# A change to a kernel

A Trainium2 kernel in raw Bass. Each change is traced through the code before it is run; then its result is given, and at the end why.

## The inputs

From the reference program:

~~~python
kernel_name = 'mk_xattn_ffn_d1_seqx_r4_4895b5'
~~~

The reference program's inputs, by name, type and shape:

~~~text
x: float32 [16, 112, 512]
ctx_2048: float32 [16, 375, 512]
mask_1xSxS2_ff0: float32 [1, 112, 375]
L0_xattn_Wq: float32 [512, 2048]
L0_xattn_bq: float32 [2048]
L0_xattn_Wk: float32 [512, 512]
L0_xattn_bk: float32 [512]
L0_xattn_Wv: float32 [512, 512]
L0_xattn_bv: float32 [512]
L0_xattn_Wo: float32 [2048, 512]
L0_xattn_qn_w: float32 [128]
L0_xattn_kn_w: float32 [128]
L0_ffn_router_w: float32 [512, 8]
L0_ffn_gate_w: float32 [8, 512, 512]
L0_ffn_up_w: float32 [8, 512, 512]
L0_ffn_down_w: float32 [8, 512, 512]
L0_ffn_shared_gate_w: float32 [512, 512]
L0_ffn_shared_up_w: float32 [512, 512]
L0_ffn_shared_down_w: float32 [512, 512]
~~~

## The kernel

This version passes the check below. Parts that the changes do not touch are left out, as marked.

~~~python
from contextlib import ExitStack
import numpy as np
import concourse.bass as bass
from concourse import mybir
F32 = mybir.dt.float32
F32R = mybir.dt.float32r
BF16 = mybir.dt.bfloat16
I32 = mybir.dt.int32
U32 = mybir.dt.uint32
ALU = mybir.AluOpType
ACT = mybir.ActivationFunctionType
AX_X = mybir.AxisListType.X
B, S, H = 16, 112, 512
SE = 375
NH, NKV, HD = 16, 4, 128
G = NH // NKV
KC = H // 128
KT = 3
TK = SE // KT
SE_EVEN = SE + SE % 2
LN_EPS, RMS_EPS = 1e-5, 1e-6
TOK = B * S
NT = TOK // 128
F = 512
# ... lines 25 to 32 stand in the diff
def wait_apart(eng, passed, sem, value):
    eng.wait_ge(sem, value)
    eng.sem_inc(passed, 1)
def xattn_ffn_kernel(nc, x, ctxT, mask, wq, bq_rows, wk, bk_rows, wv, bv_cols, qn_col, kn_col, wo,
                     router, expert_w, shared_w, out):
    with ExitStack() as outer:
        def sb(name, shape, dt=F32, into=outer):
            return into.enter_context(nc.sbuf_tensor(name, shape, dt))
        def psum(name, shape, dt=F32):
# ... lines 42 to 59 stand in the diff
        qws = a_sb("qws", [128, 1])
        mask_sb = a_sb("mask_sb", [S, SE])
        ctx_raw = a_sb("ctx_raw", [128, KC, SE])
        ctx_part = [a_sb(f"ctx_{n}", [128, KC, SE], F32R) for n in ("hi", "lo")]
        x_sb = a_sb("x_sb", [S, H])
# ... lines 65 to 71 stand in the diff
        o_sb = a_sb("o_sb", [128, G * S])
        with ExitStack() as early:
            stage = [sb(f"stage{i}", [128, PIECE], F32, early) for i in range(2)]
# ... lines 75 to 138 stand in the diff
        q_ss, q_ms, q_rs = (small[0:S, 12 + 4 * i:16 + 4 * i] for i in range(3))
        k_ss, k_ms, k_rs = (small[0:TK, 24 + 4 * i:28 + 4 * i] for i in range(3))
        top, neg_top, total, inv_total = (small[0:S, 36 + 4 * i:40 + 4 * i] for i in range(4))
        score_ps = [psum(f"score_ps{i}", [128, 512]) for i in range(2)]
        qv_ps = psum("qv_ps", [128, 512])
        k_ps = psum("k_ps", [128, 512])
        turn_ps = psum("turn_ps", [128, 512])
        pT_ps = [psum(f"pT_ps{i}", [128, 512]) for i in range(2)]
        o_ps = psum("o_ps", [128, 512])
        stage_loaded = [sem(f"stage_loaded{i}") for i in range(2)]
# ... lines 149 to 154 left out
        ln_stats, ln_step, ln_rsqrt, x_normed, x_turned, xT_hi, xT_lo = (
            sem(n) for n in ("ln_stats", "ln_step", "ln_rsqrt", "x_normed", "x_turned", "xT_hi", "xT_lo"))
        q_proj, q_biased, q_squared, q_mean, q_rsqrt, q_normed, q_turned, qT_hi, qT_lo = (
            sem(n) for n in ("q_proj", "q_biased", "q_squared", "q_mean", "q_rsqrt", "q_normed", "q_turned", "qT_hi", "qT_lo"))
        k_proj, k_biased, k_squared, k_mean, k_rsqrt, k_normed, k_turned, kT_hi, kT_lo = (
            sem(n) for n in ("k_proj", "k_biased", "k_squared", "k_mean", "k_rsqrt", "k_normed", "k_turned", "kT_hi", "kT_lo"))
        v_proj, v_hi, v_lo = sem("v_proj"), sem("v_hi"), sem("v_lo")
        scored, masked, negated, exped, inverted, p_normed, p_turned, pT_hi, pT_lo, pv_done, o_made = (
            sem(n) for n in ("scored", "masked", "negated", "exped", "inverted", "p_normed", "p_turned",
                             "pT_hi", "pT_lo", "pv_done", "o_made"))
# ... lines 165 to 176 stand in the diff
        xs_made = sem("xs_made")
# ... lines 178 to 188 stand in the diff
        V_TILE = {0: 0, 1: 1, 3: 2}
        V_BEFORE = {0: 0, 1: 1, 2: 2, 3: 2}
        def piece_part(j, which):
# ... lines 192 to 215 left out
        def steps(eng, n, step):
            pairs = (n - 2) // 2 if n % 2 == 0 else (n - 3) // 2
            for i in range(2):
                step(i, i, i == 0, False)
            with eng.Fori(1, pairs) as pair:
                for p in range(2):
                    step(2 * pair + p, p, False, False)
            for i in range(2 * pairs, n):
                step(i, i % 2, False, i == n - 1)
        def through(i, p, each=16):
            return (each // 2) * (i - p) + each
        def column(t, i):
            return t[:, bass.ds(i, 1)]
        def layer(t, i):
            return t[:, bass.ds(i, 1), :].rearrange("p a n -> p (a n)")
        def rows(t, i):
            return t[bass.ds(i * 128, 128), :]
        def later_sp(sp):
            for c in range(4):
                if c >= 2:
# ... lines 236 to 260 stand in the diff
                if not first:
                    wait(sp, h2_turned, i - 1)
# ... lines 263 to 324 stand in the diff
                nc.scalar.copy(wide_part[0][:, c, :], wo_stage[c % 2][:]).then_inc(wo_hi, 1)
            def tile(i, p, first, last):
                act.wait_ge(at_loaded, 16 * (i + 1))
                if not first:
                    wait(act, projected, i - 1)
                nc.scalar.copy(at_part[p][0][:], at_raw[:]).then_inc(at_hi, 1)
                if not first:
                    copy_hT(i - 1)
            def copy_hT(i):
                act.wait_ge(h_turned, i + 1)
# ... lines 335 to 350 stand in the diff
                nc.scalar.activation(gate_sb[:], score_ps[0][:], ACT.Silu).then_inc(silued, 1)
                if not last:
                    hT_high(i + 1)
                act.wait_ge(mid_turned, i + 1)
                nc.scalar.copy(mT_part[0][:].rearrange("p c n -> p (c n)"), pT_ps[0][:]).then_inc(mT_hi, 1)
            steps(act, NT, shared)
            def block_turned(j):
                act.wait_ge(e_turned, j + 1)
                nc.scalar.copy(blockT[:].rearrange("p c n -> p (c n)"), turn_ps[:]).then_inc(eT_copied, 1)
# ... lines 360 to 367 stand in the diff
                nc.scalar.copy(emidT[:].rearrange("p c n -> p (c n)"), pT_ps[0][:]).then_inc(e_midT, 1)
            steps(act, SLOTS, block)
        def later_dve(dve):
            for c in range(4):
                dve.wait_ge(wo_hi, c + 1)
                nc.vector.tensor_tensor(wide_part[1][:, c, :], wo_stage[c % 2][:], wide_part[0][:, c, :].bitcast(F32),
                                        ALU.subtract).then_inc(wo_lo, 1)
# ... lines 375 to 379 left out
            def tile(i, p, first, last):
                if not last:
                    low(i + 1, 1 - p)
                dve.wait_ge(projected, i + 1)
                dve.wait_ge(xin_loaded, 16 * (i + 1))
                nc.vector.tensor_tensor(x1[p][:], score_ps[p][:], x_in[:], ALU.add).then_inc(x_added, 1)
                dve.wait_ge(x_added, i + 1)
                nc.vector.bn_stats(bn128, x1[p][:]).then_inc(b_step, 1)
                wait_apart(dve, dve_passed, b_step, 2 * i + 1)
# ... lines 389 to 463 stand in the diff
            def shared(i, p, first, last):
                dve.wait_ge(placed, 1)
                dve.wait_ge(h_loaded[p], through(i, p))
                if not first:
                    wait(dve, xs_stored[p], through(i - 2, p))
                nc.vector.tensor_copy(place_now[p][:], column(place_i, i)).then_inc(now_copied, 1)
                nc.vector.tensor_scalar(xs_out[p][:], h_in[p][:], column(score, i), None, ALU.mult).then_inc(xs_made, 1)
                dve.wait_ge(upped, i + 1)
                dve.wait_ge(silued, i + 1)
                wait(dve, mid_turned, i)
                nc.vector.tensor_tensor(mid_sb[:], score_ps[1][:], gate_sb[:], ALU.mult).then_inc(mid_made, 1)
                if not last:
                    hT_low(i + 1)
                if not first:
                    add_shared(i - 1)
                dve.wait_ge(mT_hi, i + 1)
                nc.vector.tensor_tensor(mT_part[1][:].rearrange("p c n -> p (c n)"), pT_ps[0][:],
# ... lines 481 to 515 stand in the diff
            pe.wait_ge(tables, 6)
            def tile(i, p, first, last):
                pe.wait_ge(at_lo, i + 1)
                if not first:
                    wait(pe, x_added, i - 1)
                for h in range(NH):
                    ins = products(pe, score_ps[p][:], [a[:, h, :] for a in at_part[p]],
# ... lines 523 to 548 stand in the diff
                for c in range(KC):
# ... lines 550 to 562 stand in the diff
            def shared(i, p, first, last):
                pe.wait_ge(hT_lo, i + 1)
                wait(pe, mid_made, i)
                for n, done in ((0, gated), (1, upped)):
                    for c in range(KC):
# ... lines 568 to 573 stand in the diff
                    shared_down(i - 1)
                pe.wait_ge(mid_made, i + 1)
                wait(pe, mT_lo, i)
                for c in range(FC):
                    ins = nc.tensor.transpose(pT_ps[0][:, c * 128:(c + 1) * 128], mid_sb[:, c * 128:(c + 1) * 128], ident[:])
# ... lines 579 to 617 stand in the diff
            sp.dma_start(ctx_raw[:], ctxT[0]).then_inc(ctx_loaded, 16)
            for j in range(len(pieces)):
                if j >= 2:
                    sp.wait_ge(w_lo, j - 1)
                dst = stage[j % 2][:] if pieces[j][1] is not None else stage[j % 2][:].rearrange("p (c n) -> p c n", c=KC)
                sp.dma_start(dst, piece_source(j)).then_inc(stage_loaded[j % 2], 16)
                if j == 1:
                    sp.dma_start(x_sb[:], x[0]).then_inc(x_loaded, 16)
                    for dst, src in ((bk_sb, bk_rows), (bq_sb, bq_rows), (bv_sb, bv_cols), (qw_sb, qn_col), (kw_sb, kn_col)):
# ... lines 627 to 653 left out
        def _(pool):
# ... lines 655 to 660 left out
            nc.gpsimd.affine_select(out=ident[:], in_=ident[:], compare_op=ALU.not_equal, fill=1.0, base=0,
                                    pattern=[[-1, 128]], channel_multiplier=1).then_inc(ident_made, 1)
# ... lines 663 to 683 left out
        def _(act):
# ... lines 685 to 732 left out
            def attended(attend, s, g):
# ... lines 734 to 959 left out
~~~

## The check

Each version is built for the chip and then run in the instruction-level simulator with its race detector on. The run must end, and the outputs must be finite and agree with the reference within bounds. A version can fail by a data race, a semaphore race, a deadlock, NaN or inf, wrong values, a read of memory that it has not written, or a refusal by the build. The simulator fills memory that was never written with NaN and refuses most reads of bytes that still belong to an earlier tile. The race detector takes semaphore waits and drains, with what follows from them, as order. Queue order serves between TensorE's matmuls and transposes, except in the row-tile case below; on another engine it does not order a compute instruction's write after an earlier compute instruction's read, whatever the distance. It also counts as data races, when nothing orders them, two engines on one PSUM bank and 32-partition quadrant, reads included; two matmuls from different row tiles of one tiling mode into one bank and quadrant; and two Pool instructions in which different Q7 cores both read or both write the same 16 partitions, the cores being counted from each operand's start partition. A wait on an engine's compute instruction covers its earlier compute instructions. Most reads of SBUF or PSUM bytes last written under another tensor's name are refused, padding included.

## Change 1, to the kernel above

~~~diff
--- before.py
+++ after.py
@@ -25,8 +25,11 @@
 FC = F // 128
 E = 8
 SLOTS = (TOK - E) // 128 + E
+HELD_FIRST, EARLY = 3, 1
 PIECE = 2048
 LOWEST = -3.0e38
+def held_at(e):
+    return (e + HELD_FIRST) % E
 def wait(eng, sem, value):
     if not isinstance(value, int) or value > 0:
         eng.wait_ge(sem, value)
@@ -42,18 +45,54 @@
             return outer.enter_context(nc.psum_tensor(name, shape, dt))
         def sem(name):
             return outer.enter_context(nc.semaphore(name))
-        wq_part = [sb(f"wq_{n}", [128, KC, NH * HD], F32R) for n in ("hi", "lo")]
-        wide_part = wq_part
         small = sb("small", [128, 64])
         ident = sb("ident", [128, 128])
         minus_half = sb("minus_half", [128, 4])
+        a_small = ExitStack()
+        bk_sb = sb("bk_sb", [TK, NKV * HD], F32, a_small)
+        squares = sb("squares", [128, G * HD], BF16, a_small)
+        a_small.close()
+        router_sb = sb("router_sb", [128, KC, E])
+        below = sb("below", [128, 128], BF16)
+        ones = sb("ones", [128, 128], BF16)
+        iota_e = sb("iota_e", [128, NT, E])
+        slot_row = sb("slot_row", [128, SLOTS])
+        chosen_b = sb("chosen_b", [128, NT, E], BF16)
+        seen_b = sb("seen_b", [128, NT + 1, E], BF16)
+        logits = sb("logits", [128, NT, E])
+        best = sb("best", [128, NT])
+        spare = sb("spare", [128, NT, E])
+        lowest_at = sb("lowest_at", [128, NT])
+        count_i = sb("count_i", [128, 3, E], I32)
+        padded = sb("padded", [128, E])
+        start = sb("start", [128, E + 1])
+        place = sb("place", [128, NT])
+        place_i = sb("place_i", [128, NT], I32)
+        place_now = [sb(f"place_now{i}", [128, 1], I32) for i in range(2)]
+        owner = sb("owner", [128, 2, SLOTS])
+        owner_i = sb("owner_i", [128, SLOTS], I32)
+        held_i = sb("held_i", [128, SLOTS], I32)
+        score = sb("score", [128, NT])
+        c_phase = ExitStack()
+        expert_sb = sb("expert_sb", [128, E, 3, KC, F], F32, c_phase)
+        block_in = sb("block_in", [128, H], F32, c_phase)
+        blockT = sb("blockT", [128, KC, 128], F32, c_phase)
+        emid_sb = sb("emid_sb", [128, F], F32, c_phase)
+        emidT = sb("emidT", [128, FC, 128], F32, c_phase)
+        y_out = sb("y_out", [128, H], F32, c_phase)
+        c_phase.close()
+        d_phase = ExitStack()
+        gathered = sb("gathered", [128, NT, H], F32, d_phase)
+        base = sb("base", [128, NT, H], F32, d_phase)
+        d_phase.close()
+        wq_part = [sb(f"wq_{n}", [128, KC, NH * HD], F32R) for n in ("hi", "lo")]
+        wide_part = wq_part
         a_phase = ExitStack()
         def a_sb(name, shape, dt=F32):
             return sb(name, shape, dt, a_phase)
         wk_part = [a_sb(f"wk_{n}", [128, KC, NKV * HD], F32R) for n in ("hi", "lo")]
         wv_part = [a_sb(f"wv_{n}", [128, KC, NKV * HD], F32R) for n in ("hi", "lo")]
         bq_sb = a_sb("bq_sb", [S, NH * HD])
-        bk_sb = a_sb("bk_sb", [TK, NKV * HD])
         bv_sb = a_sb("bv_sb", [128, NKV])
         qw_sb = a_sb("qw_sb", [128, 1])
         kw_sb = a_sb("kw_sb", [128, 1])
@@ -65,7 +104,6 @@
         xT_part = [a_sb(f"xT_{n}", [128, KC, S], F32R) for n in ("hi", "lo")]
         q_sb = a_sb("q_sb", [S, G * HD])
         k_sb = a_sb("k_sb", [TK, NKV * HD])
-        squares = a_sb("squares", [128, G * HD], BF16)
         kT_part = [[a_sb(f"kT_{n}{p}", [128, NKV, SE_EVEN], F32R) for n in ("hi", "lo")] for p in range(2)]
         v_part = [[a_sb(f"v_{n}{p}", [TK, KT, NKV * HD], F32R) for n in ("hi", "lo")] for p in range(2)]
         qT_part = [a_sb(f"qT_{n}", [128, G * S], F32R) for n in ("hi", "lo")]
@@ -75,64 +113,34 @@
         probs = a_sb("probs", [S, G, SE])
         pT_part = [a_sb(f"pT_{n}", [TK, KT, G * S], F32R) for n in ("hi", "lo")]
         a_phase.close()
-        shared_raw = sb("shared_raw", [128, 3, KC * F])
-        acc = sb("acc", [128, NT, H])
-        router_sb = sb("router_sb", [128, KC, E])
-        below = sb("below", [128, 128], BF16)
-        ones = sb("ones", [128, 128], BF16)
-        iota_e = sb("iota_e", [128, E])
-        slot_row = sb("slot_row", [128, SLOTS])
-        chosen = sb("chosen", [128, NT, E])
-        chosen_b = sb("chosen_b", [128, E], BF16)
-        seen_b = sb("seen_b", [128, E], BF16)
-        best = sb("best", [128, NT])
-        best8 = sb("best8", [128, 8])
-        best_at = sb("best_at", [128, 8], U32)
-        best_f = sb("best_f", [128, 1])
-        logits = sb("logits", [128, E])
-        rank = sb("rank", [128, NT])
-        rank_now = sb("rank_now", [128, 1])
-        chosen_now = sb("chosen_now", [128, E])
-        spare = sb("spare", [128, E])
-        count_i = sb("count_i", [128, 3, E], I32)
-        padded = sb("padded", [128, E])
-        start = sb("start", [128, E + 1])
-        places = sb("places", [128, NT, E])
-        place = sb("place", [128, NT])
-        place_i = sb("place_i", [128, NT], I32)
-        place_now = [sb(f"place_now{i}", [128, 1], I32) for i in range(2)]
-        owner = sb("owner", [128, 2, SLOTS])
-        owner_i = sb("owner_i", [128, SLOTS], I32)
-        score = sb("score", [128, NT])
-        zeros = sb("zeros", [128, H])
         b_phase = ExitStack()
-        wo_stage = [sb(f"wo_stage{i}", [128, PIECE], F32, b_phase) for i in range(2)]
-        at_raw = sb("at_raw", [128, NH, 128], F32, b_phase)
-        at_part = [[sb(f"at_{n}{p}", [128, NH, 128], F32R, b_phase) for n in ("hi", "lo")] for p in range(2)]
         x_in = sb("x_in", [128, H], F32, b_phase)
         x1 = [sb(f"x1_{p}", [128, H], F32, b_phase) for p in range(2)]
-        h_out = [sb(f"h_out{p}", [128, H], F32, b_phase) for p in range(2)]
         hT_f = sb("hT_f", [128, KC, 128], F32, b_phase)
+        assert HELD_FIRST * 3 * KC * F * 4 == 2 * KC * NH * HD * 4 + 4 * H * 4
+        early_experts = sb("early_experts", [128, EARLY, 3, KC, F], F32, b_phase)
+        acc = sb("acc", [128, NT, H], F32, b_phase)
+        b1_phase = ExitStack()
+        wo_stage = [sb(f"wo_stage{i}", [128, PIECE], F32, b1_phase) for i in range(2)]
+        at_raw = sb("at_raw", [128, NH, 128], F32, b1_phase)
+        at_part = [[sb(f"at_{n}{p}", [128, NH, 128], F32R, b1_phase) for n in ("hi", "lo")] for p in range(2)]
+        zeros = sb("zeros", [128, H], F32, b1_phase)
+        h_out = [sb(f"h_out{p}", [128, H], F32, b1_phase) for p in range(2)]
+        b1_phase.close()
+        b2_phase = ExitStack()
+        shared_raw = [sb(f"shared_raw{i}", [128, PIECE], F32, b2_phase) for i in range(3)]
+        h_in = [sb(f"h_in{p}", [128, H], F32, b2_phase) for p in range(2)]
+        xs_out = [sb(f"xs_out{p}", [128, H], F32, b2_phase) for p in range(2)]
+        hT_part = [sb(f"hT_{n}", [128, KC, 128], F32R, b2_phase) for n in ("hi", "lo")]
+        mT_part = [sb(f"mT_{n}", [128, FC, 128], F32R, b2_phase) for n in ("hi", "lo")]
+        mid_sb = sb("mid_sb", [128, F], F32, b2_phase)
+        gate_sb = sb("gate_sb", [128, F], F32, b2_phase)
+        b2_phase.close()
         b_phase.close()
-        c_phase = ExitStack()
-        h_in = [sb(f"h_in{p}", [128, H], F32, c_phase) for p in range(2)]
-        xs_out = [sb(f"xs_out{p}", [128, H], F32, c_phase) for p in range(2)]
-        hT_part = [sb(f"hT_{n}", [128, KC, 128], F32R, c_phase) for n in ("hi", "lo")]
-        mT_part = [sb(f"mT_{n}", [128, FC, 128], F32R, c_phase) for n in ("hi", "lo")]
-        mid_sb = sb("mid_sb", [128, F], F32, c_phase)
-        gate_sb = sb("gate_sb", [128, F], F32, c_phase)
-        expert_sb = [sb(f"expert_sb{p}", [128, 3, KC, F], F32, c_phase) for p in range(2)]
-        block_in = [sb(f"block_in{p}", [128, H], F32, c_phase) for p in range(2)]
-        blockT = sb("blockT", [128, KC, 128], F32, c_phase)
-        emid_sb = sb("emid_sb", [128, F], F32, c_phase)
-        egate_sb = sb("egate_sb", [128, F], F32, c_phase)
-        emidT = sb("emidT", [128, FC, 128], F32, c_phase)
-        y_out = [sb(f"y_out{p}", [128, H], F32, c_phase) for p in range(2)]
-        gathered = h_in
-        c_phase.close()
         attended = nc.dram_tensor("attended", [128, NH, TOK], F32, kind="Internal").ap()
         h_dram = nc.dram_tensor("h_rows", [TOK, H], F32, kind="Internal").ap()
         xs_dram = nc.dram_tensor("xs_rows", [SLOTS * 128, H], F32, kind="Internal").ap()
+        x2_dram = nc.dram_tensor("x2_rows", [TOK, H], F32, kind="Internal").ap()
         y_dram = nc.dram_tensor("y_rows", [SLOTS * 128, H], F32, kind="Internal").ap()
         bn, mv, ln_var, ln_rs = small[0:S, 0:6], small[0:S, 6:8], small[0:S, 8:9], small[0:S, 9:10]
         bn128, mv128, ln_var128, ln_rs128 = small[:, 0:6], small[:, 6:8], small[:, 8:9], small[:, 9:10]
@@ -165,12 +173,12 @@
         b_consts, wo_hi, wo_lo, at_loaded, at_hi, at_lo, xin_loaded, projected, x_added = (
             sem(n) for n in ("b_consts", "wo_hi", "wo_lo", "at_loaded", "at_hi", "at_lo", "xin_loaded", "projected", "x_added"))
         wo_loaded = [sem(f"wo_loaded{i}") for i in range(2)]
-        b_step, b_var, b_rsqrt, h_made, h_turned, hT_copied, routed, logits_out, best_found, best_done, onehot, ranked, rank_out = (
-            sem(n) for n in ("b_step", "b_var", "b_rsqrt", "h_made", "h_turned", "hT_copied", "routed", "logits_out",
-                             "best_found", "best_done", "onehot", "ranked", "rank_out"))
-        tables, score_made, counted, plan, placed, owners, zeroed, rows_zeroed, shared_loaded, shared_hi, shared_lo = (
+        b_step, b_var, b_rsqrt, h_made, h_turned, hT_copied, routed, best_found, ranked = (
+            sem(n) for n in ("b_step", "b_var", "b_rsqrt", "h_made", "h_turned", "hT_copied", "routed",
+                             "best_found", "ranked"))
+        tables, score_made, counted, plan, placed, owners, zeroed, rows_zeroed, shared_hi, shared_lo = (
             sem(n) for n in ("tables", "score_made", "counted", "plan", "placed", "owners", "zeroed", "rows_zeroed",
-                             "shared_loaded", "shared_hi", "shared_lo"))
+                             "shared_hi", "shared_lo"))
         h2_turned, hT_hi, hT_lo, gated, upped, silued, mid_made, mid_turned, mT_hi, mT_lo, shared_out, shared_added = (
             sem(n) for n in ("h2_turned", "hT_hi", "hT_lo", "gated", "upped", "silued", "mid_made", "mid_turned",
                              "mT_hi", "mT_lo", "shared_out", "shared_added"))
@@ -178,11 +186,15 @@
         e_turned, eT_copied, e_gated, e_upped, e_silued, e_mid, e_mid_turned, e_midT, e_down, y_made = (
             sem(n) for n in ("e_turned", "eT_copied", "e_gated", "e_upped", "e_silued", "e_mid",
                              "e_mid_turned", "e_midT", "e_down", "y_made"))
-        h_loaded, h_stored, xs_stored, ew_loaded, block_loaded, y_stored, out_stored, rows_gathered = (
-            [sem(f"{n}{p}") for p in range(2)] for n in ("h_loaded", "h_stored", "xs_stored", "ew_loaded", "block_loaded",
-                                                         "y_stored", "out_stored", "rows_gathered"))
+        h_loaded, h_stored, xs_stored = (
+            [sem(f"{n}{p}") for p in range(2)] for n in ("h_loaded", "h_stored", "xs_stored"))
+        block_loaded, y_stored = sem("block_loaded"), sem("y_stored")
+        rows_gathered = [sem(f"rows_gathered{i}") for i in range(4)]
+        shared_loaded = [sem(f"shared_loaded{i}") for i in range(3)]
+        x2_stored, base_loaded, out_stored, expert_loaded, experts_held, chosen_made = (
+            sem(n) for n in ("x2_stored", "base_loaded", "out_stored", "expert_loaded", "experts_held", "chosen_made"))
         dve_passed, pool_passed = sem("dve_passed"), sem("pool_passed")
-        acc_made, chosen_kept, rank_kept = sem("acc_made"), sem("chosen_kept"), sem("rank_kept")
+        acc_made = sem("acc_made")
         now_copied, final_made = sem("now_copied"), sem("final_made")
         pieces = [(wk_part, None, wk), (wv_part, None, wv)] + [(wq_part, c, wq) for c in range(KC)]
         K_PIECE, V_PIECE, Q_PIECE = 1, 2, len(pieces)
@@ -236,25 +248,31 @@
                     sp.wait_ge(wo_lo, c - 1)
                 sp.dma_start(wo_stage[c % 2][:].rearrange("p (h n) -> p h n", h=4),
                              wo.rearrange("(h p) n -> p h n", p=128)[:, 4 * c:4 * c + 4, :]).then_inc(wo_loaded[c % 2], 16)
+                if c == 0:
+                    sp.dma_start(at_raw[:], attended[:, :, 0:128]).then_inc(at_loaded, 16)
+            sp.wait_ge(zeroed, 1)
+            sp.dma_start(xs_dram.rearrange("(s p) n -> p s n", p=128),
+                         zeros[:].rearrange("p (s n) -> p s n", s=1).broadcast_to([128, SLOTS, H])).then_inc(rows_zeroed, 16)
             sp.dma_start(router_sb[:], router.rearrange("(c p) e -> p c e", p=128)).then_inc(b_consts, 16)
             def load_tile(i, p, first, last):
-                wait(sp, at_lo, i)
-                sp.dma_start(at_raw[:], attended[:, :, bass.ds(i * 128, 128)]).then_inc(at_loaded, 16)
                 wait(sp, x_added, i)
                 sp.dma_start(x_in[:], rows(x.rearrange("b s h -> (b s) h"), i)).then_inc(xin_loaded, 16)
+                if not last:
+                    sp.wait_ge(at_lo, i + 1)
+                    sp.dma_start(at_raw[:], attended[:, :, bass.ds((i + 1) * 128, 128)]).then_inc(at_loaded, 16)
                 if not first:
                     store_h(i - 1, 1 - p)
             def store_h(i, p):
                 sp.wait_ge(h_made, i + 1)
                 sp.dma_start(rows(h_dram, i), h_out[p][:]).then_inc(h_stored[p], 16)
             steps(sp, NT, load_tile)
+            load_experts(sp, 0, EARLY)
+            sp.wait_ge(at_lo, NT)
+            sp.wait_ge(projected, NT)
+            for n in range(3):
+                sp.dma_start(shared_raw[n][:].rearrange("p (c n) -> p c n", c=KC),
+                             shared_w[n].rearrange("(c p) n -> p c n", p=128)).then_inc(shared_loaded[n], 16)
             store_h(NT - 1, (NT - 1) % 2)
-            for n in range(3):
-                sp.dma_start(shared_raw[:, n, :].rearrange("p (c n) -> p c n", c=KC),
-                             shared_w[n].rearrange("(c p) n -> p c n", p=128)).then_inc(shared_loaded, 16)
-            sp.wait_ge(zeroed, 1)
-            for n in range(SLOTS):
-                sp.dma_start(rows(xs_dram, n), zeros[:]).then_inc(rows_zeroed, 16)
             for p in range(2):
                 sp.wait_ge(h_stored[p], 8 * NT)
             def load_h(i, p, first, last):
@@ -263,62 +281,67 @@
                     wait(sp, xs_made, i - 1)
                 sp.dma_start(h_in[p][:], rows(h_dram, i)).then_inc(h_loaded[p], 16)
             steps(sp, NT, load_h)
+            sp.wait_ge(shared_added, NT)
+            sp.dma_start(x2_dram.rearrange("(t p) n -> p t n", p=128), acc[:]).then_inc(x2_stored, 16)
             for p in range(2):
                 sp.wait_ge(xs_stored[p], 8 * NT)
-            sp.wait_ge(owners, 1)
-            def load_block(j, p, first, last):
-                expert = sp.value_load(owner_i[0:1, bass.ds(j, 1)], min_val=0, max_val=E - 1)
-                if not first:
-                    wait(sp, e_turned, j - 1)
-                sp.dma_start(block_in[p][:], rows(xs_dram, j)).then_inc(block_loaded[p], 16)
-                if not first:
-                    wait(sp, e_down, j - 1)
+            load_block(sp, 0)
+            sp.wait_ge(x2_stored, 16)
+            load_experts(sp, EARLY, E)
+            def block(j, p, first, last):
+                if not last:
+                    sp.wait_ge(e_turned, j + 1)
+                    load_block(sp, j + 1)
+                if not first:
+                    store_y(j - 1)
+            def store_y(j):
+                sp.wait_ge(y_made, j + 1)
+                sp.dma_start(rows(y_dram, j), y_out[:]).then_inc(y_stored, 16)
+            steps(sp, SLOTS, block)
+            store_y(SLOTS - 1)
+            sp.wait_ge(e_down, SLOTS)
+            sp.dma_start(base[:], x2_dram.rearrange("(t p) n -> p t n", p=128)).then_inc(base_loaded, 16)
+            for i in range(NT):
+                sp.wait_ge(final_made, i + 1)
+                sp.dma_start(rows(out.rearrange("b s h -> (b s) h"), i), gathered[:, i, :]).then_inc(out_stored, 16)
+            sp.wait_ge(out_stored, 16 * NT)
+        def load_experts(sp, first, end):
+            for e in range(first, end):
                 for n in range(3):
-                    sp.dma_start(expert_sb[p][:, n], expert_w[n][bass.ds(expert, 1)].rearrange("a (c p) n -> p (a c) n", p=128)).then_inc(ew_loaded[p], 16)
-                if not first:
-                    store_y(j - 1, 1 - p)
-            def store_y(j, p):
-                sp.wait_ge(y_made, j + 1)
-                sp.dma_start(rows(y_dram, j), y_out[p][:]).then_inc(y_stored[p], 16)
-            steps(sp, SLOTS, load_block)
-            store_y(SLOTS - 1, (SLOTS - 1) % 2)
-            def store_out(i, p, first, last):
-                sp.wait_ge(final_made, i + 1)
-                sp.dma_start(rows(out.rearrange("b s h -> (b s) h"), i), gathered[p][:]).then_inc(out_stored[p], 16)
-            steps(sp, NT, store_out)
-            for p in range(2):
-                sp.wait_ge(out_stored[p], 8 * NT)
+                    sp.dma_start(expert_sb[:, held_at(e), n], expert_w[n][e].rearrange("(c p) n -> p c n", p=128)).then_inc(expert_loaded, 16)
+                sp.wait_ge(expert_loaded, 48 * (e + 1))
+                sp.sem_inc(experts_held, 1)
+        def load_block(sp, j):
+            sp.dma_start(block_in[:], rows(xs_dram, j)).then_inc(block_loaded, 16)
         def later_pool(pool):
             pool.wait_ge(pv_done, 4 * B)
-            nc.gpsimd.memset(ones[:], 1.0).then_inc(tables, 1)
-            nc.gpsimd.memset(below[:], 1.0).then_inc(tables, 1)
-            nc.gpsimd.memset(seen_b[:], 0.0).then_inc(tables, 1)
-            nc.gpsimd.memset(zeros[:], 0.0).then_inc(zeroed, 1)
-            nc.gpsimd.iota(iota_e[:], pattern=[[1, E]], base=0, channel_multiplier=0, allow_small_or_imprecise_dtypes=True).then_inc(tables, 1)
-            nc.gpsimd.iota(slot_row[:], pattern=[[128, SLOTS]], base=0, channel_multiplier=0, allow_small_or_imprecise_dtypes=True).then_inc(tables, 1)
-            pool.wait_ge(tables, 5)
-            nc.gpsimd.affine_select(out=below[:], in_=below[:], compare_op=ALU.is_gt, fill=0.0, base=0,
-                                    pattern=[[1, 128]], channel_multiplier=-1).then_inc(tables, 1)
+            make_tables(pool)
             def rsqrt(i, p, first, last):
                 pool.wait_ge(b_var, i + 1)
                 nc.gpsimd.tensor_tensor(ln_rs128, ln_var128, minus_half[:, 0:1], ALU.pow).then_inc(b_rsqrt, 1)
             steps(pool, NT, rsqrt)
             pool.wait_ge(placed, 1)
-            pool.wait_ge(rows_zeroed, 16 * SLOTS)
+            pool.wait_ge(rows_zeroed, 16)
             def scatter(i, p, first, last):
                 wait_apart(pool, pool_passed, xs_made, i + 1)
                 nc.gpsimd.indirect_dma_start(out=xs_dram[:, :], out_offset=bass.IndirectOffsetOnAxis(ap=place_now[p][:, 0:1], axis=0),
                                              in_=xs_out[p][:], in_offset=None).then_inc(xs_stored[p], 16)
             steps(pool, NT, scatter)
-            for p in range(2):
-                pool.wait_ge(y_stored[p], 16 * ((SLOTS + 1 - p) // 2))
-            def gather(i, p, first, last):
-                if not first:
-                    wait(pool, out_stored[p], through(i - 2, p))
-                wait_apart(pool, pool_passed, now_copied, NT + i + 1)
-                nc.gpsimd.indirect_dma_start(out=gathered[p][:], out_offset=None, in_=y_dram[:, :],
-                                             in_offset=bass.IndirectOffsetOnAxis(ap=place_now[p][:, 0:1], axis=0)).then_inc(rows_gathered[p], 16)
-            steps(pool, NT, gather)
+            pool.wait_ge(e_down, SLOTS)
+            pool.wait_ge(y_stored, 16 * SLOTS)
+            for i in range(NT):
+                nc.gpsimd.indirect_dma_start(out=gathered[:, i, :], out_offset=None, in_=y_dram[:, :],
+                                             in_offset=bass.IndirectOffsetOnAxis(ap=place_i[:, i:i + 1], axis=0)).then_inc(rows_gathered[i % 4], 16)
+        def make_tables(pool):
+            nc.gpsimd.memset(zeros[:], 0.0).then_inc(zeroed, 1)
+            nc.gpsimd.memset(ones[:], 1.0).then_inc(tables, 1)
+            nc.gpsimd.memset(below[:], 1.0).then_inc(tables, 1)
+            nc.gpsimd.memset(seen_b[:], 0.0).then_inc(tables, 1)
+            nc.gpsimd.iota(iota_e[:], pattern=[[0, NT], [1, E]], base=0, channel_multiplier=0, allow_small_or_imprecise_dtypes=True).then_inc(tables, 1)
+            nc.gpsimd.iota(slot_row[:], pattern=[[128, SLOTS]], base=0, channel_multiplier=0, allow_small_or_imprecise_dtypes=True).then_inc(tables, 1)
+            pool.wait_ge(tables, 5)
+            nc.gpsimd.affine_select(out=below[:], in_=below[:], compare_op=ALU.is_gt, fill=0.0, base=0,
+                                    pattern=[[1, 128]], channel_multiplier=-1).then_inc(tables, 1)
         def later_act(act):
             for c in range(4):
                 act.wait_ge(wo_loaded[c % 2], 16 * (c // 2 + 1))
@@ -335,16 +358,16 @@
                 nc.scalar.copy(hT_f[:].rearrange("p c n -> p (c n)"), turn_ps[:]).then_inc(hT_copied, 1)
             steps(act, NT, tile)
             copy_hT(NT - 1)
-            act.wait_ge(best_done, 2 * NT)
-            nc.scalar.activation(score[:], best[:], ACT.Sigmoid).then_inc(score_made, 1)
             for n in range(3):
-                act.wait_ge(shared_loaded, 16 * 3)
+                act.wait_ge(shared_loaded[n], 16)
                 act.wait_ge(projected, NT)
-                nc.scalar.copy(wide_part[0][:, n, :], shared_raw[:, n, :]).then_inc(shared_hi, 1)
+                nc.scalar.copy(wide_part[0][:, n, :], shared_raw[n][:]).then_inc(shared_hi, 1)
             def hT_high(i):
                 act.wait_ge(h2_turned, i + 1)
                 nc.scalar.copy(hT_part[0][:].rearrange("p c n -> p (c n)"), turn_ps[:]).then_inc(hT_hi, 1)
             hT_high(0)
+            act.wait_ge(best_found, 1)
+            nc.scalar.activation(score[:], best[:], ACT.Sigmoid).then_inc(score_made, 1)
             def shared(i, p, first, last):
                 act.wait_ge(gated, i + 1)
                 wait(act, mid_made, i)
@@ -360,8 +383,8 @@
             block_turned(0)
             def block(j, p, first, last):
                 act.wait_ge(e_gated, j + 1)
-                wait(act, e_mid, j)
-                nc.scalar.activation(egate_sb[:], score_ps[0][:], ACT.Silu).then_inc(e_silued, 1)
+                wait(act, e_mid_turned, j)
+                nc.scalar.activation(emid_sb[:], score_ps[0][:], ACT.Silu).then_inc(e_silued, 1)
                 if not last:
                     block_turned(j + 1)
                 act.wait_ge(e_mid_turned, j + 1)
@@ -389,75 +412,28 @@
                 nc.vector.bn_aggr(mv128, bn128).then_inc(b_step, 1)
                 dve.wait_ge(b_step, 2 * i + 2)
                 nc.vector.tensor_scalar(ln_var128, mv128[:, 1:2], LN_EPS, None, ALU.add).then_inc(b_var, 1)
-                if not first:
-                    route(i - 1)
                 dve.wait_ge(b_rsqrt, i + 1)
                 if not first:
                     wait(dve, h_stored[p], through(i - 2, p))
                     wait(dve, h_turned, i - 1)
                 nc.vector.tensor_scalar(layer(acc, i), x1[p][:], 1.0, None, ALU.mult).then_inc(acc_made, 1)
                 nc.vector.tensor_scalar(h_out[p][:], x1[p][:], mv128[:, 0:1], ln_rs128, ALU.subtract, ALU.mult).then_inc(h_made, 1)
-            def route(i):
-                dve.wait_ge(routed, i + 1)
-                nc.vector.tensor_copy(logits[:], k_ps[:, 0:E]).then_inc(logits_out, 1)
-                dve.wait_ge(tables, 6)
-                dve.wait_ge(logits_out, i + 1)
-                nc.vector.max(out=best8[:], in_=logits[:]).then_inc(best_done, 1)
-                dve.wait_ge(best_done, 2 * i + 1)
-                nc.vector.tensor_scalar(column(best, i), best8[:, 0:1], 1.0, None, ALU.mult).then_inc(best_done, 1)
-                nc.vector.max_index(best_at[:], best8[:], logits[:]).then_inc(best_found, 1)
-                dve.wait_ge(best_found, 2 * i + 1)
-                nc.vector.tensor_copy(best_f[:], best_at[:, 0:1]).then_inc(best_found, 1)
-                dve.wait_ge(best_found, 2 * i + 2)
-                nc.vector.tensor_scalar(chosen_now[:], iota_e[:], best_f[:, 0:1], None, ALU.is_equal).then_inc(onehot, 1)
-                dve.wait_ge(onehot, 3 * i + 1)
-                nc.vector.tensor_copy(chosen_b[:], chosen_now[:]).then_inc(onehot, 1)
-                nc.vector.tensor_scalar(layer(chosen, i), chosen_now[:], 1.0, None, ALU.mult).then_inc(chosen_kept, 1)
-                dve.wait_ge(ranked, i + 1)
-                nc.vector.tensor_tensor_reduce(spare[:], o_ps[:, 0:E], chosen_now[:], 1.0, 0.0, ALU.mult, ALU.add,
-                                               rank_now[:]).then_inc(rank_out, 1)
-                dve.wait_ge(rank_out, i + 1)
-                nc.vector.tensor_scalar(column(rank, i), rank_now[:], 1.0, None, ALU.mult).then_inc(rank_kept, 1)
-                nc.vector.tensor_tensor(seen_b[:], seen_b[:], chosen_b[:], ALU.add).then_inc(onehot, 1)
             steps(dve, NT, tile)
-            route(NT - 1)
-            step_no = [0]
-            def done(ins):
-                step_no[0] += 1
-                ins.then_inc(plan, 1)
-                dve.wait_ge(plan, step_no[0])
-            dve.wait_ge(counted, 1)
-            dve.wait_ge(rank_kept, NT)
-            dve.wait_ge(chosen_kept, NT)
-            dve.wait_ge(acc_made, NT)
-            done(nc.vector.tensor_scalar(spare[:], o_ps[:, 0:E], 127.0, None, ALU.add))
-            done(nc.vector.tensor_copy(count_i[:, 0, :], spare[:]))
-            done(nc.vector.tensor_single_scalar(count_i[:, 1, :], count_i[:, 0, :], 7, ALU.arith_shift_right))
-            done(nc.vector.tensor_copy(spare[:], count_i[:, 1, :]))
-            done(nc.vector.tensor_scalar(padded[:], spare[:], 128.0, None, ALU.mult))
-            done(nc.vector.memset(start[:], 0.0))
-            for e in range(E):
-                done(nc.vector.tensor_tensor(start[:, e + 1:e + 2], start[:, e:e + 1], padded[:, e:e + 1], ALU.add))
-            done(nc.vector.tensor_tensor(places[:], chosen[:], start[:, 0:E].rearrange("p (a e) -> p a e", a=1).broadcast_to([128, NT, E]), ALU.mult))
-            done(nc.vector.tensor_reduce(place[:], places[:], AX_X, ALU.add))
-            done(nc.vector.tensor_tensor(place[:], place[:], rank[:], ALU.add))
-            nc.vector.tensor_copy(place_i[:], place[:]).then_inc(placed, 1)
-            done(nc.vector.memset(owner[:], 0.0))
-            for e in range(1, E):
-                done(nc.vector.scalar_tensor_tensor(out=owner[:, e % 2, :], in0=slot_row[:], scalar=start[:, e:e + 1], in1=owner[:, (e - 1) % 2, :],
-                                                    op0=ALU.is_ge, op1=ALU.add))
-            nc.vector.tensor_copy(owner_i[:], owner[:, (E - 1) % 2, :]).then_inc(owners, 1)
-            for n in range(3):
-                dve.wait_ge(shared_hi, n + 1)
-                nc.vector.tensor_tensor(wide_part[1][:, n, :], shared_raw[:, n, :], wide_part[0][:, n, :].bitcast(F32),
-                                        ALU.subtract).then_inc(shared_lo, 1)
-            dve.wait_ge(placed, 1)
-            dve.wait_ge(score_made, 1)
             def hT_low(i):
                 dve.wait_ge(hT_hi, i + 1)
                 nc.vector.tensor_tensor(hT_part[1][:].rearrange("p c n -> p (c n)"), turn_ps[:],
                                         hT_part[0][:].rearrange("p c n -> p (c n)").bitcast(F32), ALU.subtract).then_inc(hT_lo, 1)
+            def shared_low(n):
+                dve.wait_ge(shared_hi, n + 1)
+                nc.vector.tensor_tensor(wide_part[1][:, n, :], shared_raw[n][:], wide_part[0][:, n, :].bitcast(F32),
+                                        ALU.subtract).then_inc(shared_lo, 1)
+            shared_low(0)
+            shared_low(1)
             hT_low(0)
+            make_plan(dve)
+            shared_low(2)
+            dve.wait_ge(placed, 1)
+            dve.wait_ge(score_made, 1)
             def add_shared(i):
                 dve.wait_ge(shared_out, i + 1)
                 nc.vector.tensor_tensor(layer(acc, i), o_ps[:], layer(acc, i), ALU.add).then_inc(shared_added, 1)
@@ -481,35 +457,64 @@
                                         mT_part[0][:].rearrange("p c n -> p (c n)").bitcast(F32), ALU.subtract).then_inc(mT_lo, 1)
             steps(dve, NT, shared)
             add_shared(NT - 1)
-            def out_y(j, p):
+            def out_y(j):
                 dve.wait_ge(e_down, j + 1)
-                if not (isinstance(j, int) and j < 2):
-                    dve.wait_ge(y_stored[p], through(j - 2, p))
-                nc.vector.tensor_copy(y_out[p][:], o_ps[:]).then_inc(y_made, 1)
+                wait(dve, y_stored, 16 * j)
+                nc.vector.tensor_copy(y_out[:], o_ps[:]).then_inc(y_made, 1)
             def block(j, p, first, last):
                 dve.wait_ge(e_upped, j + 1)
                 dve.wait_ge(e_silued, j + 1)
-                wait(dve, e_mid_turned, j)
-                nc.vector.tensor_tensor(emid_sb[:], score_ps[1][:], egate_sb[:], ALU.mult).then_inc(e_mid, 1)
-                if not first:
-                    out_y(j - 1, 1 - p)
+                nc.vector.tensor_tensor(emid_sb[:], score_ps[1][:], emid_sb[:], ALU.mult).then_inc(e_mid, 1)
+                if not first:
+                    out_y(j - 1)
             steps(dve, SLOTS, block)
-            out_y(SLOTS - 1, (SLOTS - 1) % 2)
-            def place_of(i, p):
-                dve.wait_ge(placed, 1)
-                if not (isinstance(i, int) and i < 2):
-                    dve.wait_ge(rows_gathered[p], through(i - 2, p))
-                nc.vector.tensor_copy(place_now[p][:], column(place_i, i)).then_inc(now_copied, 1)
-            def finish(i, p, first, last):
-                if first:
-                    for q in range(2):
-                        dve.wait_ge(xs_stored[q], 8 * NT)
-                    place_of(0, 0)
-                if not last:
-                    place_of(i + 1, 1 - p)
-                dve.wait_ge(rows_gathered[p], through(i, p))
-                nc.vector.tensor_tensor(gathered[p][:], layer(acc, i), gathered[p][:], ALU.add).then_inc(final_made, 1)
-            steps(dve, NT, finish)
+            out_y(SLOTS - 1)
+            dve.wait_ge(base_loaded, 16)
+            for i in range(NT):
+                dve.wait_ge(rows_gathered[i % 4], 16 * (i // 4 + 1))
+                nc.vector.tensor_tensor(gathered[:, i, :], base[:, i, :], gathered[:, i, :], ALU.add).then_inc(final_made, 1)
+        def make_plan(dve):
+            step_no = [0]
+            def done(ins):
+                step_no[0] += 1
+                ins.then_inc(plan, 1)
+                dve.wait_ge(plan, step_no[0])
+            def over_experts(t):
+                return t.rearrange("p (t a) -> p t a", a=1).broadcast_to([128, NT, E])
+            def over_tiles(t):
+                return t.rearrange("p (a e) -> p a e", a=1).broadcast_to([128, NT, E])
+            dve.wait_ge(routed, NT)
+            done(nc.vector.tensor_copy(logits[:].rearrange("p t e -> p (t e)"), k_ps[:, 0:NT * E]))
+            nc.vector.tensor_reduce(best[:], logits[:], AX_X, ALU.max).then_inc(best_found, 1)
+            dve.wait_ge(best_found, 1)
+            done(nc.vector.tensor_tensor(spare[:], logits[:], over_experts(best[:]), ALU.is_lt))
+            done(nc.vector.scalar_tensor_tensor(out=spare[:], in0=spare[:], scalar=float(E), in1=iota_e[:], op0=ALU.mult, op1=ALU.add))
+            done(nc.vector.tensor_reduce(lowest_at[:], spare[:], AX_X, ALU.min))
+            done(nc.vector.tensor_tensor(chosen_b[:], iota_e[:], over_experts(lowest_at[:]), ALU.is_equal))
+            for t in range(NT):
+                done(nc.vector.tensor_tensor(seen_b[:, t + 1, :], seen_b[:, t, :], chosen_b[:, t, :], ALU.add))
+            nc.vector.sem_inc(chosen_made, 1)
+            dve.wait_ge(ranked, 1)
+            done(nc.vector.tensor_scalar(spare[:, 0, :], o_ps[:, NT * E:(NT + 1) * E], 127.0, None, ALU.add))
+            done(nc.vector.tensor_copy(count_i[:, 0, :], spare[:, 0, :]))
+            done(nc.vector.tensor_single_scalar(count_i[:, 1, :], count_i[:, 0, :], 7, ALU.arith_shift_right))
+            done(nc.vector.tensor_copy(spare[:, 0, :], count_i[:, 1, :]))
+            done(nc.vector.tensor_scalar(padded[:], spare[:, 0, :], 128.0, None, ALU.mult))
+            done(nc.vector.memset(start[:], 0.0))
+            for e in range(E):
+                done(nc.vector.tensor_tensor(start[:, e + 1:e + 2], start[:, e:e + 1], padded[:, e:e + 1], ALU.add))
+            done(nc.vector.tensor_tensor(spare[:], o_ps[:, 0:NT * E].rearrange("p (t e) -> p t e", t=NT), over_tiles(start[:, 0:E]), ALU.add))
+            done(nc.vector.tensor_tensor(spare[:], spare[:], chosen_b[:], ALU.mult))
+            done(nc.vector.tensor_reduce(place[:], spare[:], AX_X, ALU.add))
+            nc.vector.tensor_copy(place_i[:], place[:]).then_inc(placed, 1)
+            done(nc.vector.memset(owner[:], 0.0))
+            for e in range(1, E):
+                done(nc.vector.scalar_tensor_tensor(out=owner[:, e % 2, :], in0=slot_row[:], scalar=start[:, e:e + 1], in1=owner[:, (e - 1) % 2, :],
+                                                    op0=ALU.is_ge, op1=ALU.add))
+            done(nc.vector.tensor_copy(owner_i[:], owner[:, (E - 1) % 2, :]))
+            done(nc.vector.tensor_scalar(held_i[:], owner_i[:], HELD_FIRST, None, ALU.add))
+            done(nc.vector.tensor_single_scalar(held_i[:], held_i[:], E - 1, ALU.bitwise_and))
+            nc.vector.sem_inc(owners, 1)
         def later_pe(pe):
             pe.wait_ge(wo_lo, 4)
             pe.wait_ge(b_consts, 16)
@@ -523,26 +528,24 @@
                                    [w[:, h // 4, (h % 4) * H:(h % 4 + 1) * H] for w in wide_part], h == 0, h == NH - 1)
                 ins.then_inc(projected, 1)
                 if not first:
-                    route(i - 1, 1 - p, False)
-            def route(i, p, last):
+                    route(i - 1, 1 - p)
+            def route(i, p):
                 pe.wait_ge(h_made, i + 1)
+                wait(pe, hT_copied, i)
                 for c in range(KC):
                     ins = nc.tensor.transpose(turn_ps[:, c * 128:(c + 1) * 128], h_out[p][:, c * 128:(c + 1) * 128], ident[:])
                 ins.then_inc(h_turned, 1)
                 pe.wait_ge(hT_copied, i + 1)
-                wait(pe, logits_out, i)
                 for c in range(KC):
-                    ins = nc.tensor.matmul(k_ps[:, 0:E], hT_f[:, c, :], router_sb[:, c, :], start=(c == 0), stop=(c == KC - 1))
+                    ins = nc.tensor.matmul(k_ps[:, bass.ds(i * E, E)], hT_f[:, c, :], router_sb[:, c, :], start=(c == 0), stop=(c == KC - 1))
                 ins.then_inc(routed, 1)
-                pe.wait_ge(onehot, 3 * i + 2)
-                wait(pe, rank_out, i)
-                nc.tensor.matmul(o_ps[:, 0:E], below[:], chosen_b[:], start=True, stop=False)
-                nc.tensor.matmul(o_ps[:, 0:E], ones[:], seen_b[:], start=False, stop=True).then_inc(ranked, 1)
-                if last:
-                    pe.wait_ge(onehot, 3 * NT)
-                    nc.tensor.matmul(o_ps[:, 0:E], ones[:], seen_b[:], start=True, stop=True).then_inc(counted, 1)
             steps(pe, NT, tile)
-            route(NT - 1, (NT - 1) % 2, True)
+            route(NT - 1, (NT - 1) % 2)
+            def rank():
+                pe.wait_ge(chosen_made, 1)
+                nc.tensor.matmul(o_ps[:, 0:NT * E], below[:], chosen_b[:].rearrange("p t e -> p (t e)"), start=True, stop=False)
+                nc.tensor.matmul(o_ps[:, 0:NT * E], ones[:], seen_b[:, 0:NT, :].rearrange("p t e -> p (t e)"), start=False, stop=True)
+                nc.tensor.matmul(o_ps[:, NT * E:(NT + 1) * E], ones[:], seen_b[:, NT, :], start=True, stop=True).then_inc(ranked, 1)
             def turn_h(i, p):
                 pe.wait_ge(h_loaded[p], through(i, p))
                 wait(pe, hT_lo, i)
@@ -550,13 +553,15 @@
                     ins = nc.tensor.transpose(turn_ps[:, c * 128:(c + 1) * 128], h_in[p][:, c * 128:(c + 1) * 128], ident[:])
                 ins.then_inc(h2_turned, 1)
             turn_h(0, 0)
-            pe.wait_ge(shared_lo, 3)
-            pe.wait_ge(plan, 6)
+            pe.wait_ge(shared_lo, 2)
             def weights(n):
                 return [w[:, n, :].rearrange("p (c n) -> p c n", c=KC) for w in wide_part]
             def shared_down(i):
                 pe.wait_ge(mT_lo, i + 1)
                 wait(pe, shared_added, i)
+                if isinstance(i, int) and i == 0:
+                    pe.wait_ge(shared_lo, 3)
+                    pe.wait_ge(placed, 1)
                 for c in range(FC):
                     ins = products(pe, o_ps[:], [m[:, c, :] for m in mT_part], [w[:, c, :] for w in weights(2)], c == 0, c == FC - 1)
                 ins.then_inc(shared_out, 1)
@@ -568,6 +573,8 @@
                         ins = products(pe, score_ps[n][:], [t[:, c, :] for t in hT_part], [w[:, c, :] for w in weights(n)],
                                        c == 0, c == KC - 1)
                     ins.then_inc(done, 1)
+                if first:
+                    rank()
                 if not last:
                     turn_h(i + 1, 1 - p)
                 if not first:
@@ -579,39 +586,43 @@
                 ins.then_inc(mid_turned, 1)
             steps(pe, NT, shared)
             shared_down(NT - 1)
-            def turn_block(j, p):
-                pe.wait_ge(block_loaded[p], through(j, p))
+            def turn_block(j):
+                pe.wait_ge(block_loaded, 16 * (j + 1))
                 wait(pe, eT_copied, j)
                 for c in range(KC):
-                    ins = nc.tensor.transpose(turn_ps[:, c * 128:(c + 1) * 128], block_in[p][:, c * 128:(c + 1) * 128], ident[:])
+                    ins = nc.tensor.transpose(turn_ps[:, c * 128:(c + 1) * 128], block_in[:, c * 128:(c + 1) * 128], ident[:])
                 ins.then_inc(e_turned, 1)
-            turn_block(0, 0)
-            def down(j, p):
+            turn_block(0)
+            pe.wait_ge(owners, 1)
+            def down(j, held):
                 pe.wait_ge(e_midT, j + 1)
                 if isinstance(j, int) and j == 0:
                     pe.wait_ge(shared_added, NT)
                 wait(pe, y_made, j)
                 for c in range(FC):
-                    ins = nc.tensor.matmul(o_ps[:], emidT[:, c, :], expert_sb[p][:, 2, c, :], start=(c == 0), stop=(c == FC - 1))
+                    ins = nc.tensor.matmul(o_ps[:], emidT[:, c, :], expert_sb[:, bass.ds(held, 1), 2, c, :].rearrange("p a n -> p (a n)"), start=(c == 0), stop=(c == FC - 1))
                 ins.then_inc(e_down, 1)
             def block(j, p, first, last):
+                owner_now = pe.value_load(owner_i[0:1, bass.ds(j, 1)], min_val=0, max_val=E - 1)
+                held = pe.value_load(held_i[0:1, bass.ds(j, 1)], min_val=0, max_val=E - 1)
+                pe.wait_ge(experts_held, owner_now + 1)
                 pe.wait_ge(eT_copied, j + 1)
-                pe.wait_ge(ew_loaded[p], through(j, p, 48))
                 wait(pe, e_mid, j)
                 for n, done in ((0, e_gated), (1, e_upped)):
                     for c in range(KC):
-                        ins = nc.tensor.matmul(score_ps[n][:], blockT[:, c, :], expert_sb[p][:, n, c, :], start=(c == 0), stop=(c == KC - 1))
+                        ins = nc.tensor.matmul(score_ps[n][:], blockT[:, c, :], expert_sb[:, bass.ds(held, 1), n, c, :].rearrange("p a n -> p (a n)"), start=(c == 0), stop=(c == KC - 1))
                     ins.then_inc(done, 1)
-                if not first:
-                    down(j - 1, 1 - p)
                 if not last:
-                    turn_block(j + 1, 1 - p)
+                    turn_block(j + 1)
+                if not first:
+                    held_before = pe.value_load(held_i[0:1, bass.ds(j - 1, 1)], min_val=0, max_val=E - 1)
+                    down(j - 1, held_before)
                 pe.wait_ge(e_mid, j + 1)
                 for c in range(FC):
                     ins = nc.tensor.transpose(pT_ps[0][:, c * 128:(c + 1) * 128], emid_sb[:, c * 128:(c + 1) * 128], ident[:])
                 ins.then_inc(e_mid_turned, 1)
             steps(pe, SLOTS, block)
-            down(SLOTS - 1, (SLOTS - 1) % 2)
+            down(SLOTS - 1, pe.value_load(held_i[0:1, SLOTS - 1:SLOTS], min_val=0, max_val=E - 1))
         block = outer.enter_context(nc.Block())
         @block.sync
         def _(sp):
~~~

### Trace

1. Hunks in order.
 - Constants: `HELD_FIRST, EARLY = 3, 1`, `held_at`.
 - SBUF layout: tables moved ahead of `wq_part`. `a_small`, `c_phase`, `d_phase`, `b1_phase` and `b2_phase` are overlays. `expert_sb` holds all eight experts.
 - Semaphores: `shared_loaded` becomes three and `rows_gathered` four. `block_loaded`, `y_stored` and `out_stored` become single.
 - SP: early `at_raw` load, one broadcast zero DMA, experts loaded in order, `x2_dram` store, unrolled output.
 - Pool: `make_tables`, 14 unrolled gathers indexed by `place_i`.
 - ACT: sigmoid moved, gate written to `emid_sb`.
 - DVE: `route` removed, `make_plan` added, final loop unrolled.
 - PE: logits in `k_ps` columns `i*E`, `rank`, expert chosen by register.

2. Space. SLOTS = 1784//128 + 8 = 21.
 - `small`, `ident` and `minus_half` take 784 B.
 - The tables: 128+256+256+448+84+224+240+448+56+448+56+96+32+36+56+56+8+168+84+84+56 = 3320 B, so 4104 B in all.
 - `c_phase`: 8·24576 + 5·2048 = 206848 B. The total is 210952 B plus under 800 B if each tensor is padded to 32 B.
 - `a_phase` with `wq_part`: 65536+32768+8192+28+1500+6000+12000+2048+3584+4096+24064+24576+3584+1792, plus the larger of stage (16384) and probs with pT (16752). That is 206520 B, or 210624 B with the small tensors.
 - Both stay below about 208 KiB, the usable figure the Trainium skill's SBUF page gives. The space fits.

3. Does the early expert land on live data? Offsets from `wq_part`: `wide_part` 0–65536, then `x_in`, `x1` and `hT_f` to 73728, then `early_experts` to 98304. `held_at(0)` = 3 starts at 3·24576 = 73728, so it fills exactly that reserve. Loads and reads both use the name `expert_sb`. `acc` is 98304–126976, `b1` 126976–190464 and `b2` 126976–172032. No overlap with live data.

4. Overlays in phase B. `shared_raw` lies over `wo_stage` and `at_raw`; SP first does `sp.wait_ge(at_lo, NT)` and `sp.wait_ge(projected, NT)`. `h_in`, `xs_out`, `hT_part` and `mT_part` lie over `at_part`, whose last PE reads precede `projected` = 14. `router_sb` and the tables lie over `bk_sb` and `squares`; Pool waits `pv_done` 4·B, and SP loads the router after `zeroed`. The first `at_raw` load relies on the end of SP's attention loop, which is left out, so nothing is concluded there.

5. Was DVE's ordering lost with `dve.wait_ge(tables, 6)`? `make_plan` reads `iota_e`, `seen_b` and `slot_row`. PE does `pe.wait_ge(tables, 6)` before any `projected`, and DVE waits `projected`, so the order follows.

6. Tile loop, trips 0, 1, middle, 13. SP trip i waits `x_added` i and `at_lo` i+1, both finished by DVE trip i−1 (at i = 0 by the first `low`). It then loads tile i+1, which DVE's `low(i + 1)` needs. `store_h(i - 1)` comes after, so no cycle arises. ACT's `hT_f` write waits `h_turned` i+1, which covers PE's previous router matmuls. `turn_ps` gains `wait(pe, hT_copied, i)`.

7. PSUM. `k_ps` receives 14·8 = 112 columns, each group closed before the next `start`. The Trainium skill's PSUM page says that flag clears bits, not data, so earlier logits remain. `rank` writes `o_ps` 0:112, then 112:120. DVE's last plan read of `o_ps` precedes `placed`, and `shared_down(0)` has `pe.wait_ge(placed, 1)`. The bank is ordered.

8. Could plan and rank lock up? DVE does `shared_low(0)`, `shared_low(1)` and `hT_low(0)` before `make_plan`, so PE reaches `rank()` in `shared(0)`. DVE raises `chosen_made` and PE raises `ranked`. ACT waits `best_found`, which DVE raises without needing ACT again. It proceeds.

9. Values. Adding `start` to every rank, masking by `chosen_b` and reducing gives the chosen start plus rank. Ties take the lowest index through `min`. `held_i` = (owner+3) & 7 matches `held_at`. The counts are at most 14 in `seen_b`, exact in bf16.

10. Expert phase. `experts_held` reaches e+1 only after `expert_loaded` 48·(e+1), with no later expert issued before that wait. The later experts follow `shared_added` NT, `xs_stored` and `x2_stored`, so old weights and `acc` are free. For block j, `load_block(j+1)` precedes `store_y(j-1)` on SP, and PE's `turn_block(j+1)` precedes `down(j-1)`, so no cycle. `emid_sb`: ACT waits `e_mid_turned` j and DVE waits `e_silued` j+1. `y_out` is guarded by `y_stored` 16·j. Trip 20 ends with a separate `down` and `store_y`. PE now makes 21 `value_load` calls; the Trainium skill does not say what that costs in registers.

11. Final overlay. `gathered` (0–28672) and `base` (28672–57344) lie over held experts 0 to 2. Pool and SP both wait `e_down` SLOTS first, and Pool also waits `y_stored` 16·21. The buffers are free.

12. Do the gathers have a sound completion count? Pool issues
`for i in range(NT): ... .then_inc(rows_gathered[i % 4], 16)`
with no wait between trips. The old `gather` waited `now_copied`, raised by `place_of` only after `rows_gathered[p]` for gather i−2; that wait is gone. So `rows_gathered[0]` gets 16 from each of gathers 0, 4, 8 and 12, `[1]` from 1, 5, 9 and 13, and so on, all possibly in flight together.

13. DVE at i = 0 waits `rows_gathered[0]` ≥ 16 and reads `gathered[:, 0, :]`. Gather 4 may supply part or all of that count. At i = 4 the wait is 32, which 0 and 8 could meet; at i = 12 it is 64, the full total and therefore sound. Does a shared Pool queue close this? The Trainium skill's DMA page says queue placement does not order DMA completion, and that two in-flight DMAs on one semaphore let an earlier count pass too soon. Four semaphores separate only neighbours. DVE's `base_loaded` wait says nothing of the gathers. Nothing printed orders gather 0 before gather 4's increment.

14. Contrast with other new counts: `out_stored` is waited once at 16·14, and each `shared_loaded[n]` serves a single DMA. Those are sound.

15. Forecast: layout, banks, plan and expert rotation should hold. The four gather semaphores can have their waits met by different increments on every schedule, so a semaphore race is expected at the final additions. A data race on `gathered` would be the same fault seen second. The residual doubt is how strictly the detector treats DMAs of one Pool queue.

Verdict before the run: it fails with a semaphore race (chance of passing: 25 in 100).

### Result

The version failed with a semaphore race.

~~~text
SemaphoreRace: DVE (I-3818) waits for semaphore $216 rows_gathered0 >= 16, which can be met by Pool (I-749) (incremented it to 16) and also by Pool (I-785) (incremented it to 64): on hardware the wait may pass after either.
~~~

## Trying a fix

Steps 12 and 13 found this: DVE's `rows_gathered0 >= 16` is the trip-0 wait, and the two Pool increments, to 16 and to 64, come from unordered gathers on `rows_gathered[0]`. Each gather must follow its predecessor's completion; a Pool wait supplies that without more semaphores.

~~~diff
--- before.py
+++ after.py
@@ -331,4 +331,5 @@
             pool.wait_ge(y_stored, 16 * SLOTS)
             for i in range(NT):
+                wait(pool, rows_gathered[i % 4], 16 * (i // 4))
                 nc.gpsimd.indirect_dma_start(out=gathered[:, i, :], out_offset=None, in_=y_dram[:, :],
                                              in_offset=bass.IndirectOffsetOnAxis(ap=place_i[:, i:i + 1], axis=0)).then_inc(rows_gathered[i % 4], 16)
~~~

Gather i now issues only after gather i-4 has completed, so every later increment follows those that DVE counted. The waits are 0, 16, 32 and 48, each reached by gathers already issued, so no deadlock arises; four may remain in flight. No space or semaphore is added. The remaining risk is a second fault in the final overlay or in the output values, hidden by this message. Chance of passing: 86 in 100.

The patched version passed the check.

The run confirms that the wait before each gather removes the race and that no other fault stops the check; the patched version was not run on a chip. The patch cures the fault. It gives up having all 14 gathers in flight: at most four remain. "Each gather must follow its predecessor's completion" is too strong: the patch orders only gathers on one semaphore, and by the same rule a semaphore per gather would also serve, though that was not run.

## Why change 1 failed

The deciding rule is on the Trainium skill's DMA page: a later DMA on a shared semaphore can fill an earlier one's count. Before the change, gather i waited for a `now_copied` that `place_of` raised only once gather i−2, on the same semaphore, was in. A chip could be harmed: that page reports stale data on trn2 from such sharing in one test program. This kernel's own chip behaviour is not run.

The trace in hindsight. Steps 12 and 13 decided it, and they hold: the lost `now_copied` pacing, several gathers in flight per semaphore, and a wait for 16 out of 64.

The result settles step 15's doubt: the detector does not take the Pool queue as ordering these increments. The patched version, which adds only a Pool wait before the gathers, passed, so the space, overlays, plan, expert rotation and step 10's `value_load` calls were accepted. Step 4 left the first `at_raw` load open on omitted lines; that pass closes it for the check, not for a chip.

To carry over. When unrolling DMAs removes the waits that paced them, list every DMA that can be in flight on each semaphore. A wait below the total of those increments does not identify which transfer has landed.
